# Transformer block: normalised biased multi-head attention plus an FP8 linear branch

A Trainium2 kernel in raw Bass, and a series of changes to it. Each change is traced through the code, then its result is given.

The kernel normalises x, turns it, and runs H heads through `over_heads`, with each engine working through its own instruction stream and ordered against the others by counted semaphores alone. For each head the tensor engine projects q, k and v from operands split into high and low parts, the scalar engine copies and exponentiates, the vector engine masks, reduces and forms low parts, and GPSIMD splits v and the weights (those for q, k and v from head 1 on). From head 1 on, q and k are turned in two steps: `turn_blocks` transposes 32×32 blocks of `qk_n` into `turned`, and `move_qk` on the sync queue sends those blocks to their places in `qk_raw`. `qk_hi` and `qk_lo` then read `qk_raw` into `qT_hi`, `kT_hi`, `qT_lo` and `kT_lo`. `turned` and `qk_raw` have two slots chosen by `k % 2`, and `blocks_turned`, `qk_moved` and `qk_split` count their handover, with NPAIR = 4 moves for each head.

## The inputs

The reference program's inputs, by name, type and shape:

~~~text
L0_attn_x: float32 [1, 1024, 256]
L0_attn_Wq: float32 [256, 2048]
L0_attn_Wk: float32 [256, 2048]
L0_attn_Wv: float32 [256, 2048]
L0_attn_Wproj: float32 [2048, 256]
L0_attn_q_rms_w: float32 [128]
L0_attn_k_rms_w: float32 [128]
L0_attn_subln_w: float32 [128]
L0_ffn_weight: float8_e4m3fn [256, 256]
L0_ffn_weight_scale: float32 []
L0_ffn_input_scale: bfloat16 []
~~~

## The kernel

This version passes the check below. Parts that the changes do not touch are left out, as marked.

~~~python
import numpy as np
import concourse.bass as bass
from concourse import mybir
from contextlib import ExitStack
def build_block(nc, x, wq, wk, wv, wproj, q_w, k_w, sub_w, ffn_w, ffn_ws, ffn_xs, out):
    f32, f32r, bf16 = mybir.dt.float32, mybir.dt.float32r, mybir.dt.bfloat16
    i32, u8 = mybir.dt.int32, mybir.dt.uint8
    ALU, ACT, AX = mybir.AluOpType, mybir.ActivationFunctionType, mybir.AxisListType
    P = 128
    T, C = x.shape[0], x.shape[1]
    D = q_w.shape[0]
    H = wq.shape[1] // D
    NT = T // P
    KT = C // P
    NPAIR = NT // 2
    EPS = 1e-5
    SCALE = float(D) ** -0.5
    BIG = 1e30
    E4M3_MAX = 448.0
    ORDER = [3, 4, 2, 5, 1, 6, 0, 7]
    GROUPS = [sorted(ORDER[:4], reverse=True), sorted(ORDER[4:], reverse=True)]
    RANK = {i: (g, GROUPS[g].index(i)) for g in range(2) for i in GROUPS[g]}
    CHUNKS = [[(j, min(j + 4, i + 1)) for j in range(0, i + 1, 4)] for i in ORDER]
    CHUNK0 = [sum(len(c) for c in CHUNKS[:s]) for s in range(NT + 1)]
    CPH = CHUNK0[NT]
    WIDE = 4
    NEEDS = [max(ORDER[:s + 1]) // 2 + 1 for s in range(NT)]
    def past(eng, sem, count):
        if not isinstance(count, int) or count > 0:
            eng.wait_ge(sem, count)
    ctx = ExitStack()
    with ctx:
        def sb(name, shape, dt=f32):
            return ctx.enter_context(nc.sbuf_tensor(name, shape, dt))
        def pb(name, shape, dt=f32):
            return ctx.enter_context(nc.psum_tensor(name, shape, dt))
        def sem(name):
            return ctx.enter_context(nc.semaphore(name))
        ident = sb("ident", [P, P])
        ident_b = sb("ident_b", [P, P], bf16)
        minus_half = sb("minus_half", [P, NT])
        slopes = sb("slopes", [P, H])
        dist = sb("dist", [P, T])
        acc = sb("acc", [P, NT, C])
        xT_hi = sb("xT_hi", [P, KT, T], f32r)
        xT_lo = sb("xT_lo", [P, KT, T], f32r)
        w_raw = sb("w_raw", [P, 2, KT, 3 * D])
        w_hi = sb("w_hi", [P, 2, KT, 3 * D], f32r)
        w_lo = sb("w_lo", [P, 2, KT, 3 * D], f32r)
        wp_raw = sb("wp_raw", [P, 2, C])
        wp_hi = sb("wp_hi", [P, 2, C], f32r)
        wp_lo = sb("wp_lo", [P, 2, C], f32r)
        stage = sb("stage", [P, 2, 2, 3 * D])
        squares = sb("squares", [P, 2, 2 * D])
        qk_ms = sb("qk_ms", [P, 2, 4])
        qk_r = sb("qk_r", [P, 2, 4])
        qk_n = sb("qk_n", [P, 2, 2, 2, D])
        turned = sb("turned", [P, 2, 4 * P])
        qk_raw = sb("qk_raw", [P, 2, 4 * P])
        qT_hi = sb("qT_hi", [P, 2, T], f32r)
        qT_lo = sb("qT_lo", [P, 2, T], f32r)
        kT_hi = sb("kT_hi", [P, 2, T], f32r)
        kT_lo = sb("kT_lo", [P, 2, T], f32r)
        v_hi = sb("v_hi", [P, 2, NT, D], f32r)
        v_lo = sb("v_lo", [P, 2, NT, D], f32r)
        bias = sb("bias", [P, 2, T])
        probs = sb("probs", [P, 2, T])
        neg_max = sb("neg_max", [P, 2, NT])
        row_sum = sb("row_sum", [P, 2, 2, 4])
        pT_hi = [sb(f"pT_hi{g}", [P, WIDE, 4 * P], f32r) for g in range(2)]
        pT_lo = [sb(f"pT_lo{g}", [P, WIDE, 4 * P], f32r) for g in range(2)]
        pT_hi_far = [sb(f"pT_hi_far{g}", [P, GROUPS[g][0] + 1 - WIDE, 2 * P], f32r) for g in range(2)]
        pT_lo_far = [sb(f"pT_lo_far{g}", [P, GROUPS[g][0] + 1 - WIDE, 2 * P], f32r) for g in range(2)]
        yT_hi = sb("yT_hi", [P, 2, 4 * P], f32r)
        yT_lo = sb("yT_lo", [P, 2, 4 * P], f32r)
        y_raw = sb("y_raw", [P, 2, 4 * P])
        y_sq = sb("y_sq", [P, 4 * P])
        y_ms = sb("y_ms", [P, 2, 4])
        y_el2 = sb("y_el2", [P, 2, 4])
        y_r = sb("y_r", [P, 2, 4])
        q_col = sb("q_col", [P, 4])
        stats = sb("stats", [P, NT, 6])
        mean_var = sb("mean_var", [P, NT, 2])
        rstd = sb("rstd", [P, NT])
        xs_b = sb("xs_b", [P, 1], bf16)
        ffn_s = sb("ffn_s", [P, 4])
        w8 = sb("w8", [P, KT, C], mybir.dt.from_np(np.dtype("uint8")))
        wb = sb("wb", [P, KT, C], bf16)
        w8T = sb("w8T", [P, KT, C], bf16)
        xqT = sb("xqT", [P, KT, P], bf16)
        x_u = sb("x_u", [P, KT * P])
        x_m = sb("x_m", [P, KT * P])
        score_big = pb("score_big", [P, 1024])
        score_small = pb("score_small", [P, 512])
        pT_ps = [pb(f"pT_ps{b}", [P, 512]) for b in range(2)]
        yT_ps = pb("yT_ps", [P, 512])
        qkv_ps = pb("qkv_ps", [P, 512])
# ... lines 98 to 123 left out
        ffn_ready = sem("ffn_ready")
        ffn_added = sem("ffn_added")
        qkv_ready = sem("qkv_ready")
        qkv_read = sem("qkv_read")
        qk_squared = sem("qk_squared")
        qk_meansq = sem("qk_meansq")
        qk_normed = sem("qk_normed")
        qk_summed = sem("qk_summed")
        qk_r_ready = sem("qk_r_ready")
        w_hi_done = sem("w_hi_done")
        wp_scaled = sem("wp_scaled")
        wp_hi_done = sem("wp_hi_done")
        wq_col_ready = sem("wq_col_ready")
        qkT_ready = sem("qkT_ready")
        qkT_hi_done = sem("qkT_hi_done")
        v_hi_done = sem("v_hi_done")
        v_split = sem("v_split")
        bias_ready = sem("bias_ready")
        scores_ready = sem("scores_ready")
        scores_masked = sem("scores_masked")
        probs_ready = sem("probs_ready")
        pT_ready = sem("pT_ready")
        pT_hi_done = sem("pT_hi_done")
        pT_split = sem("pT_split")
        yT_ready = sem("yT_ready")
        y_hi_done = sem("y_hi_done")
        y_squared = sem("y_squared")
        y_split = sem("y_split")
        y_copied = sem("y_copied")
        y_turned = sem("y_turned")
        y_summed = sem("y_summed")
        y_meaned = sem("y_meaned")
        el2_ready = sem("el2_ready")
        y_normed = sem("y_normed")
        proj_ready = sem("proj_ready")
        proj_added = sem("proj_added")
        blocks_turned = sem("blocks_turned")
        qk_moved = [sem(f"qk_moved{b}") for b in range(2)]
        qk_split = sem("qk_split")
        stored = sem("stored")
        block = ctx.enter_context(nc.Block())
        wq_v = wq.rearrange("(k p) (h d) -> p k h d", p=P, d=D)
        wk_v = wk.rearrange("(k p) (h d) -> p k h d", p=P, d=D)
        wv_v = wv.rearrange("(k p) (h d) -> p k h d", p=P, d=D)
        wp_v = wproj.rearrange("(h p) c -> p h c", p=P)
        x_v = x.rearrange("(t p) c -> p t c", p=P)
        out_v = out.rearrange("(t p) c -> p t c", p=P)
        def over_heads(eng, body):
            body(0, 0, None, 0)
            body(1, 1, 0, 1)
            with eng.Fori(1, H // 2 - 1) as pair:
                body(pair * 2, 0, pair, None)
                body(pair * 2 + 1, 1, None, pair + 1)
            body(H - 2, 0, NT - 1, None)
            body(H - 1, 1, None, None)
        def scale_qk(eng, h, k):
            eng.tensor_tensor(
                qk_n[:, k % 2], stage_of(h, k)[:, :, 0:2 * D].rearrange("p t (a d) -> p t a d", d=D),
                qk_r[:, k % 2, :].rearrange("p (t a) -> p t a", a=2).unsqueeze(3).broadcast_to([P, 2, 2, D]),
                ALU.mult).then_inc(qk_normed, 1)
        w8T_ps = misc[:, :].bitcast(bf16)
        WARM_UP = 24
        KEEP_WARM = 10
        def qkv_bank(h, k):
            return yT_ps if isinstance(h, int) and k % 2 and (h == 0 or h == 1 and k <= 5) else qkv_ps
        def xT_bank(n):
            return (pT_ps[0][:, :], pT_ps[1][:, :], misc[:, :], score_small[:, :])[n]
        def first_ps(k):
            return (score_big[:, 0:4 * P], score_big[:, 4 * P:8 * P], misc[:, :], pT_ps[1][:, :])[k]
        def stage_of(h, k):
            if isinstance(h, int) and h == 0 and k >= 2:
                room = (turned if k == 2 else qk_raw)[:, :, :].rearrange("p b n -> p (b n)")
                return room[:, 0:6 * D].rearrange("p (t n) -> p t n", t=2)
            return stage[:, k % 2]
        def squares_of(h, k):
            if isinstance(h, int) and h == 0 and k % 2:
                return y_raw[:, 0, :].rearrange("p (t n) -> p t n", t=2)
            return squares[:, :, :]
        def bias_xn(t):
            return bias[:, t // 4, (t % 4) * C:(t % 4 + 1) * C]
        def is_last(h):
            return isinstance(h, int) and h == H - 1
        def is_first(h):
            return isinstance(h, int) and h == 0
        def has_head(h):
            return not (isinstance(h, int) and h >= H)
        def ss_ps(h, g):
            if is_last(h):
                return qkv_ps[:, :] if g == 0 else score_big[:, 4 * P:8 * P]
            return misc[:, :] if g == 0 else yT_ps[:, :]
        def proj_ps(h, g, half):
            if is_last(h):
                return (score_small[:, :], score_big[:, 0:4 * P], qkv_ps[:, :], misc[:, :])[2 * g + half]
            return (misc[:, :], yT_ps[:, :], qkv_ps[:, :], misc[:, :])[2 * g + half]
        def pT_at(near, far, g, a, b):
            return near[g][:, a:b, :] if b <= WIDE else far[g][:, a - WIDE:b - WIDE, :]
        def by_block(ap):
            return ap.rearrange("p (t a c) -> p t a c", t=2, a=4)
        def moved(k, which):
            return qk_raw[:, k % 2, :].rearrange("p (a t w c) -> p t w a c", a=4, t=2, w=2)[:, :, which]
        def score_at(i):
            w = (i + 1) * P
            if i < 4:
                return score_small, 0, [(0, w)]
            if w == 640:
                return score_big, 128, [(0, 384), (384, 640)]
            return score_big, 0, [(0, 512), (512, w)]
        @block.sync
        def _(sp):
            for n in range(4):
                quarter = slice(n * NT // 4, (n + 1) * NT // 4)
                sp.dma_start(acc[:, quarter, :], x_v[:, quarter, :]).then_inc(x_loaded[n], 16)
            def load_w(h, par):
                for n, w in enumerate((wq_v, wk_v, wv_v)):
                    sp.dma_start(w_raw[:, par, :, n * D:(n + 1) * D], w[:, :, h, :]).then_inc(w_loaded[par], 16)
            def load_wp(h, par):
                sp.dma_start(wp_raw[:, par, :], wp_v[:, h, :]).then_inc(wp_loaded[par], 16)
            def move_qk(h, k):
                m = NPAIR * (h - 1) + k
                sp.wait_ge(blocks_turned, m + 1)
                sp.nop(nofuse=True)
                sp.wait_ge(qk_split, m + NPAIR - 1)
                sp.nop(nofuse=True)
                if isinstance(h, int) and h == 1 and k < 2:
                    sp.wait_ge(v_split, NPAIR)
                    sp.wait_ge(qk_normed, NPAIR)
                for a in range(4):
                    for b in range(4):
                        sp.dma_start(qk_raw[32 * b:32 * b + 32, k % 2, a * P:(a + 1) * P],
                                     turned[32 * a:32 * a + 32, k % 2, b * P:(b + 1) * P]).then_inc(qk_moved[k % 2], 16)
            load_w(0, 0)
            load_w(1, 1)
            load_wp(0, 0)
            def head(h, par, tile, after):
                if has_head(h + 2):
                    sp.wait_ge(w_split, h + 1)
                    load_w(h + 2, par)
                if not is_last(h):
                    past(sp, wp_split, h)
                    load_wp(h + 1, 1 - par)
                    for k in range(NPAIR):
                        move_qk(h + 1, k)
            over_heads(sp, head)
            for g in range(2):
                for n, i in enumerate(GROUPS[g]):
                    if n % 2 == 0:
                        sp.wait_ge(proj_added, 4 * (H - 1) + 2 * g + n // 2 + 1)
                    sp.dma_start(out_v[:, i, :], acc[:, i, :]).then_inc(stored, 16)
            sp.wait_ge(stored, 16 * NT)
        @block.gpsimd
        def _(pool):
            steps = [0]
            def link(ins):
                steps[0] += 1
                ins.then_inc(pool_step, 1)
                pool.wait_ge(pool_step, steps[0])
            def then_x(ins, t, step):
                ins.then_inc(x_stepped, 1)
                pool.wait_ge(x_stepped, t * 3 + step)
                pool.nop(nofuse=True)
            pool.memset(minus_half[:, :], -0.5)
            link(pool.memset(ident[:, :], 0.0))
            pool.affine_select(out=ident[:, :], in_=ident[:, :], compare_op=ALU.not_equal, fill=1.0, base=0,
                               pattern=[[-1, P]], channel_multiplier=1).then_inc(const_ready, 1)
            pool.wait_ge(const_ready, 1)
            pool.tensor_copy(ident_b[:, :], ident[:, :]).then_inc(const_ready, 1)
            for h in range(H):
                pool.memset(slopes[:, h:h + 1], float(np.float32(2.0 ** (-0.5 * (h + 1)))))
            link(pool.iota(dist[:, :], pattern=[[-1, T]], base=T - P, channel_multiplier=1,
                           allow_small_or_imprecise_dtypes=True))
            pool.affine_select(out=dist[:, :], in_=dist[:, :], compare_op=ALU.is_ge, fill=BIG, base=T - P,
                               pattern=[[-1, T]], channel_multiplier=1).then_inc(const_ready, 1)
# ... lines 296 to 299 left out
            def split_w(h, par):
                pool.wait_ge(w_loaded[par], 48 * (h // 2 + 1) if isinstance(h, int) else (h - par) * 24 + 48)
                past(pool, qkv_ready, (h - 1) * NT)
                pool.nop(nofuse=True)
                pool.tensor_copy(w_hi[:, par], w_raw[:, par]).then_inc(w_hi_done, 1)
                pool.wait_ge(w_hi_done, h + 1)
                pool.tensor_tensor(w_lo[:, par], w_raw[:, par], w_hi[:, par].bitcast(f32),
                                   ALU.subtract).then_inc(w_split, 1)
            def split_wp(h, par):
                pool.wait_ge(wp_loaded[par], 16 * (h // 2 + 1) if isinstance(h, int) else (h - par) * 8 + 16)
                past(pool, proj_ready, (h - 1) * 4)
                pool.nop(nofuse=True)
                pool.tensor_scalar(wp_raw[:, par], wp_raw[:, par], q_col[:, 3:4], None,
                                   ALU.mult).then_inc(wp_scaled, 1)
                pool.wait_ge(wp_scaled, h + 1)
                pool.nop(nofuse=True)
                pool.tensor_copy(wp_hi[:, par], wp_raw[:, par]).then_inc(wp_hi_done, 1)
                pool.wait_ge(wp_hi_done, h + 1)
                pool.tensor_tensor(wp_lo[:, par], wp_raw[:, par], wp_hi[:, par].bitcast(f32),
                                   ALU.subtract).then_inc(wp_split, 1)
            def norm_qk(h, k):
                n = NPAIR * h + k
                pool.wait_ge(qk_meansq, n + 1)
                pool.tensor_tensor(qk_r[:, k % 2, :], qk_ms[:, k % 2, :], minus_half[:, 0:4],
# ... lines 324 to 327 left out
                if isinstance(h, int) and h == 1 and k < 2:
                    pool.wait_ge(qkT_ready, NPAIR - 1 + k)
                else:
                    pool.wait_ge(blocks_turned, n - NPAIR - 1)
                scale_qk(pool, h, k)
            def split_v(h, par, k):
                n = NPAIR * h + k
                pool.wait_ge(qkv_read, 2 * n + 2)
                past(pool, yT_ready, 2 * (h - 1))
                pool.nop(nofuse=True)
                v = stage_of(h, k)[:, :, 2 * D:3 * D]
                pool.tensor_copy(v_hi[:, par, 2 * k:2 * k + 2, :], v).then_inc(v_hi_done, 1)
                pool.wait_ge(v_hi_done, n + 1)
                pool.nop(nofuse=True)
                pool.tensor_tensor(v_lo[:, par, 2 * k:2 * k + 2, :], v, v_hi[:, par, 2 * k:2 * k + 2, :].bitcast(f32),
                                   ALU.subtract).then_inc(v_split, 1)
            def clip_x(t):
                tokens = slice(t * P, (t + 1) * P) if isinstance(t, int) else bass.ds(t * P, P)
                flat = x_u[:, :].rearrange("p (k t) -> p k t", t=P)
                then_x(pool.tensor_tensor(flat, xT_hi[:, :, tokens].bitcast(f32), xT_lo[:, :, tokens].bitcast(f32), ALU.add), t, 1)
                then_x(pool.tensor_scalar(x_u[:, :], x_u[:, :], ffn_s[:, 1:2], 1.0, ALU.mult, ALU.mult), t, 2)
                pool.tensor_scalar(x_u[:, :], x_u[:, :], E4M3_MAX, -E4M3_MAX, ALU.min, ALU.max).then_inc(x_clipped, 1)
            def round_x(t):
                pool.wait_ge(x_step_ready, t + 1)
                past(pool, ffn_ready, t)
                pool.nop(nofuse=True)
                then_x(pool.tensor_tensor(x_u[:, :], x_u[:, :], x_m[:, :], ALU.add), t, 3)
                pool.tensor_tensor(xqT[:, :, :].rearrange("p k t -> p (k t)"), x_u[:, :], x_m[:, :],
                                   ALU.subtract).then_inc(xq_ready, 1)
            def norm_y(h, g):
                pool.wait_ge(y_meaned, 2 * h + g + 1)
                pool.tensor_tensor(y_r[:, g, :], y_ms[:, g, :], minus_half[:, 0:4], ALU.pow).then_inc(y_normed, 1)
# ... lines 360 to 365 left out
            norm_qk(0, 3)
            for k in range(NPAIR):
                split_v(0, 0, k)
            pool.wait_ge(small_loaded, 80)
# ... lines 370 to 401 left out
        def _(pe):
            def product(dst, a_hi, a_lo, b_hi, b_lo, start=True, stop=True):
                pe.matmul(dst, a_hi, b_hi, start=start, stop=False)
                pe.matmul(dst, a_hi, b_lo, start=False, stop=False)
                return pe.matmul(dst, a_lo, b_hi, start=False, stop=stop)
            def project(h, par, k):
                if k == 0:
                    pe.wait_ge(w_split, h + 1)
                past(pe, qkv_read, NT * h + k - (1 if isinstance(h, int) and (h == 0 or h == 1 and k <= 6) else 0))
                if k == 0 and not (isinstance(h, int) and h <= 2):
                    pe.wait_ge(proj_added, 4 * (h - 3) + 3)
                for kt in range(KT):
                    at = (slice(None), kt, slice(k * P, (k + 1) * P))
                    last = product(qkv_bank(h, k)[:, 0:3 * D], xT_hi[at], xT_lo[at], w_hi[:, par, kt], w_lo[:, par, kt],
                                   start=kt == 0, stop=kt == KT - 1)
                last.then_inc(qkv_ready, 1)
            def transpose_first(k):
                pe.wait_ge(qk_normed, k + 1)
                for a in range(2):
                    for t in range(2):
                        last = pe.transpose(first_ps(k)[:, (2 * a + t) * P:(2 * a + t + 1) * P],
                                            qk_n[:, k % 2, t, a, :], ident[:, :])
                last.then_inc(qkT_ready, 1)
            def score(h, par, s):
                i, n = ORDER[s], NT * h + s
                if s == 0 or NEEDS[s] > NEEDS[s - 1]:
                    pe.wait_ge(qk_split, NPAIR * h + NEEDS[s])
                past(pe, scores_masked, n - 1)
                ps, at, parts = score_at(i)
                q = (slice(None), par, slice(i * P, (i + 1) * P))
                for a, b in parts:
                    last = product(ps[:, at + a:at + b], qT_hi[q], qT_lo[q], kT_hi[:, par, a:b], kT_lo[:, par, a:b])
                last.then_inc(scores_ready, 1)
            def transpose_probs(h, s):
                pe.wait_ge(probs_ready, NT * h + s + 1)
                for k, (a, b) in enumerate(CHUNKS[s]):
                    c = CPH * h + CHUNK0[s] + k
                    ps = pT_ps[(CHUNK0[s] + k) % 2]
                    past(pe, pT_split, c - 1)
                    if is_first(h) and s == 1 and k == 0:
                        pe.wait_ge(qk_split, NPAIR)
                    for j in range(a, b):
                        last = pe.transpose(ps[:, (j - a) * P:(j - a + 1) * P],
                                            probs[:, s % 2, j * P:(j + 1) * P], ident[:, :])
                    last.then_inc(pT_ready, 1)
            def attend(h, par, g, half):
# ... lines 448 to 450 left out
                if half == 0:
                    pe.wait_ge(pT_split, CPH * h + CHUNK0[4 * (g + 1)])
                    pe.wait_ge(v_split, NPAIR * h + GROUPS[g][0] // 2 + 1)
                    past(pe, y_split, 2 * h + g)
                    if g == 0:
                        past(pe, y_squared, 2 * h)
                    if g == 0 and is_first(h):
                        pe.wait_ge(qkv_read, NT + 6)
# ... lines 459 to 504 left out
            def transpose_x(n):
                half, kt = n // KT, n % KT
                pe.wait_ge(xn_ready, 4 * half + 4)
                for t in range(4):
                    last = pe.transpose(xT_bank(n)[:, t * P:(t + 1) * P],
                                        bias_xn(4 * half + t)[:, kt * P:(kt + 1) * P], ident[:, :])
                last.then_inc(xT_ready, 1)
            def warm(count):
                for _ in range(count):
                    pe.matmul(score_big[:, 0:4 * P], ident_b[:, :], ident_b[:, :].unsqueeze(1).broadcast_to([P, 4, P]),
                              start=True, stop=True)
            def transpose_w8():
                pe.wait_ge(wb_ready, 1)
                pe.wait_ge(qk_split, NPAIR)
                for o in range(KT):
                    for i in range(KT):
                        last = pe.transpose(w8T_ps[:, (i * KT + o) * P:(i * KT + o + 1) * P],
                                            wb[:, o, i * P:(i + 1) * P], ident_b[:, :])
                last.then_inc(w8T_ready, 1)
            def ffn(h, t):
                pe.wait_ge(xq_ready, t + 1)
                pe.wait_ge(y_split, 2 * h)
                for kt in range(KT):
                    last = pe.matmul(yT_ps[:, 0:C], xqT[:, kt, :], w8T[:, kt, :], start=kt == 0, stop=kt == KT - 1)
                last.then_inc(ffn_ready, 1)
# ... lines 530 to 597 left out
                    if s == 7 and not first:
                        project_out(h - 1, 1 - par, 1, 1)
                    transpose_probs(h, s)
                    if s == 7 and first:
                        transpose_w8()
                    if s == 7 and has_head(h + 2):
                        project(h + 2, par, 0)
            over_heads(pe, head)
            turn_y(H - 1, 0)
            project_out(H - 1, 1, 0, 0)
            project_out(H - 1, 1, 0, 1)
            attend(H - 1, 1, 1, 0)
            attend(H - 1, 1, 1, 1)
            turn_y(H - 1, 1)
            project_out(H - 1, 1, 1, 0)
            project_out(H - 1, 1, 1, 1)
        @block.scalar
        def _(act):
            def copy_qkv(h, k):
                n, pair = NT * h + k, NPAIR * h + k // 2
                act.wait_ge(qkv_ready, n + 1)
                if k % 2 == 0 and not is_first(h):
                    last = k // 2 + 1 if isinstance(h, int) and h == 1 and k <= 2 else pair - 1
                    act.wait_ge(v_split, last)
                    act.wait_ge(qk_normed, last)
                act.activation(stage_of(h, k // 2)[:, k % 2, :], qkv_bank(h, k)[:, 0:3 * D], ACT.Copy).then_inc(qkv_read, 1)
            def square_qk(h, k):
                n = NPAIR * h + k
                act.wait_ge(qkv_read, 2 * n + 2)
                past(act, qk_meansq, n - (1 if is_first(h) else 0))
                act.activation(squares_of(h, k), stage_of(h, k)[:, :, 0:2 * D], ACT.Square).then_inc(qk_squared, 1)
            def first_hi(k):
                act.wait_ge(qkT_ready, k + 1)
                at = slice(2 * k * P, (2 * k + 2) * P)
                act.activation(qT_hi[:, 0, at], first_ps(k)[:, 0:2 * P], ACT.Copy, scale=q_col[:, 2:3])
                act.activation(kT_hi[:, 0, at], first_ps(k)[:, 2 * P:4 * P], ACT.Copy).then_inc(qkT_hi_done, 1)
            def qk_hi(h, par, k):
                act.wait_ge(qk_moved[k % 2], 256 * (2 * (h - 1) + k // 2 + 1))
                at = slice(2 * k * P, (2 * k + 2) * P)
                act.activation(by_block(qT_hi[:, par, at]), moved(k, 0), ACT.Copy, scale=q_col[:, 2:3])
                act.activation(by_block(kT_hi[:, par, at]), moved(k, 1), ACT.Copy).then_inc(qkT_hi_done, 1)
            def exps(h, par, s):
                i, n = ORDER[s], NT * h + s
                g, r = RANK[i]
                act.wait_ge(scores_masked, n + 1)
                act.activation(probs[:, s % 2, 0:(i + 1) * P], probs[:, s % 2, 0:(i + 1) * P], ACT.Exp,
                               bias=neg_max[:, par, s:s + 1], scale=-1.0,
                               accum_out=row_sum[:, par, g, r:r + 1]).then_inc(probs_ready, 1)
            def probs_hi(h, s):
                g, r = RANK[ORDER[s]]
                for k, (a, b) in enumerate(CHUNKS[s]):
                    act.wait_ge(pT_ready, CPH * h + CHUNK0[s] + k + 1)
                    act.activation(pT_at(pT_hi, pT_hi_far, g, a, b)[:, :, r * P:(r + 1) * P],
                                   pT_ps[(CHUNK0[s] + k) % 2][:, 0:(b - a) * P].rearrange("p (j t) -> p j t", t=P),
                                   ACT.Copy).then_inc(pT_hi_done, 1)
            def y_out(h, g):
                act.wait_ge(yT_ready, 2 * h + g + 1)
                act.activation(y_raw[:, g, :], yT_ps[:, :], ACT.Copy).then_inc(y_copied, 1)
                act.activation(yT_hi[:, g, :], yT_ps[:, :], ACT.Copy).then_inc(y_hi_done, 1)
            def square_y(h, g):
                act.wait_ge(y_turned, 2 * h + g + 1)
                past(act, y_summed, 2 * h + g)
                act.activation(y_sq[:, :], ss_ps(h, g), ACT.Square).then_inc(y_squared, 1)
            def make_bias(h, par):
                past(act, scores_masked, NT * (h - 1))
                act.activation(bias[:, par, :], dist[:, :], ACT.Copy, scale=slopes[:, bass.ds(h, 1)]
                               ).then_inc(bias_ready, 1)
            act.dma_start(q_col[:, 0:1], q_w).then_inc(small_loaded, 16)
            act.dma_start(q_col[:, 1:2], k_w).then_inc(small_loaded, 16)
            act.dma_start(q_col[:, 3:4], sub_w).then_inc(small_loaded, 16)
            act.dma_start(xs_b[:, :], ffn_xs.broadcast_to([P, 1])).then_inc(small_loaded, 16)
            act.dma_start(ffn_s[:, 2:3], ffn_ws.broadcast_to([P, 1])).then_inc(small_loaded, 16)
            act.dma_start(w8[:, :, :], ffn_w.rearrange("(k p) i -> p k i", p=P)).then_inc(w8_loaded, 16)
            act.wait_ge(w_loaded[0], 48)
            act.activation(w_hi[:, 0], w_raw[:, 0], ACT.Copy).then_inc(w_hi_done, 1)
            def round_xT(n):
                half, kt = n // KT, n % KT
                act.wait_ge(xT_ready, n + 1)
                act.activation(xT_hi[:, kt, half * 512:(half + 1) * 512], xT_bank(n),
                               ACT.Copy).then_inc(xT_hi_done, 1)
# ... lines 678 to 764 left out
                        probs_hi(h, 6)
                        exps(h, par, 7)
                        if first:
                            act.wait_ge(wb_ready, 1)
                        y_out(h, 0)
                        if not last:
                            qk_hi(h + 1, 1 - par, 2)
                        if first:
                            act.wait_ge(w8T_ready, 1)
                            act.activation(w8T[:, :, :].rearrange("p k o -> p (k o)"), w8T_ps[:, 0:KT * C],
                                           ACT.Copy).then_inc(w8T_read, 1)
            over_heads(act, head)
            probs_hi(H - 1, NT - 1)
            square_y(H - 1, 0)
            y_out(H - 1, 1)
            square_y(H - 1, 1)
        @block.vector
        def _(dve):
            steps = [0]
            def link(ins):
                steps[0] += 1
                ins.then_inc(dve_step, 1)
                dve.wait_ge(dve_step, steps[0])
            def mean_squares(h, k):
                n = NPAIR * h + k
                dve.wait_ge(qk_squared, n + 1)
                past(dve, qk_normed, n - 1)
                dve.tensor_reduce(qk_ms[:, k % 2, :], squares_of(h, k).rearrange("p t (a d) -> p (t a) d", d=D),
                                  AX.X, ALU.add).then_inc(qk_summed, 1)
                dve.wait_ge(qk_summed, n + 1)
                dve.tensor_scalar(qk_ms[:, k % 2, :], qk_ms[:, k % 2, :], 1.0 / D, EPS,
                                  ALU.mult, ALU.add).then_inc(qk_meansq, 1)
            def turn_blocks(h, k):
                m = NPAIR * (h - 1) + k
                dve.wait_ge(qk_normed, m + NPAIR + 1)
                if isinstance(h, int) and h == 1 and k < 2:
                    dve.wait_ge(v_split, NPAIR - 1)
                past(dve, qk_moved[k % 2], 256 * (2 * (h - 1) + k // 2))
                dve.nop(nofuse=True)
                dve.transpose(turned[:, k % 2, :].rearrange("p (b n c) -> p b n c", b=4, n=4),
                              qk_n[:, k % 2].rearrange("p t a (b c) -> p b (t a) c", b=4)).then_inc(blocks_turned, 1)
            def first_lo(k):
                dve.wait_ge(qkT_hi_done, k + 1)
                at = slice(2 * k * P, (2 * k + 2) * P)
                dve.scalar_tensor_tensor(qT_lo[:, 0, at], first_ps(k)[:, 0:2 * P], q_col[:, 2:3],
                                         qT_hi[:, 0, at].bitcast(f32), ALU.mult, ALU.subtract)
                dve.tensor_tensor(kT_lo[:, 0, at], first_ps(k)[:, 2 * P:4 * P], kT_hi[:, 0, at].bitcast(f32),
                                  ALU.subtract).then_inc(qk_split, 1)
            def qk_lo(h, par, k):
                dve.wait_ge(qkT_hi_done, NPAIR * h + k + 1)
                at = slice(2 * k * P, (2 * k + 2) * P)
                for t in range(2):
                    dve.scalar_tensor_tensor(by_block(qT_lo[:, par, at])[:, t], moved(k, 0)[:, t], q_col[:, 2:3],
                                             by_block(qT_hi[:, par, at].bitcast(f32))[:, t], ALU.mult, ALU.subtract)
                dve.tensor_tensor(by_block(kT_lo[:, par, at]), moved(k, 1), by_block(kT_hi[:, par, at].bitcast(f32)),
                                  ALU.subtract).then_inc(qk_split, 1)
            def mask(h, par, s):
                i, n = ORDER[s], NT * h + s
                ps, at, _ = score_at(i)
                w = (i + 1) * P
                dve.wait_ge(scores_ready, n + 1)
                if s == 0:
                    dve.wait_ge(bias_ready, h + 1)
                s2, h2 = (s - 2, h) if s >= 2 else (s - 2 + NT, h - 1)
                past(dve, pT_ready, CPH * h2 + CHUNK0[s2 + 1])
                dve.nop(nofuse=True)
                dve.tensor_tensor_reduce(out=probs[:, s % 2, 0:w], in0=ps[:, at:at + w],
                                         in1=bias[:, par, (NT - 1 - i) * P:(NT - 1 - i) * P + w],
                                         scale=1.0, scalar=3.0e38, op0=ALU.add, op1=ALU.min,
                                         accum_out=neg_max[:, par, s:s + 1]).then_inc(scores_masked, 1)
            def probs_lo(h, s):
                g, r = RANK[ORDER[s]]
                for k, (a, b) in enumerate(CHUNKS[s]):
                    dve.wait_ge(pT_hi_done, CPH * h + CHUNK0[s] + k + 1)
                    dve.tensor_tensor(pT_at(pT_lo, pT_lo_far, g, a, b)[:, :, r * P:(r + 1) * P],
                                      pT_ps[(CHUNK0[s] + k) % 2][:, 0:(b - a) * P].rearrange("p (j t) -> p j t", t=P),
                                      pT_at(pT_hi, pT_hi_far, g, a, b)[:, :, r * P:(r + 1) * P].bitcast(f32),
                                      ALU.subtract).then_inc(pT_split, 1)
            def y_lo(h, g):
                dve.wait_ge(y_hi_done, 2 * h + g + 1)
                dve.tensor_tensor(yT_lo[:, g, :], yT_ps[:, :], yT_hi[:, g, :].bitcast(f32),
                                  ALU.subtract).then_inc(y_split, 1)
            def y_mean(h, par, g):
                dve.scalar_tensor_tensor(y_el2[:, g, :], row_sum[:, par, g, :], EPS, row_sum[:, par, g, :],
                                         ALU.mult, ALU.mult).then_inc(el2_ready, 1)
                dve.wait_ge(y_squared, 2 * h + g + 1)
                dve.tensor_reduce(y_ms[:, g, :], y_sq[:, :].rearrange("p (r d) -> p r d", d=D),
                                  AX.X, ALU.add).then_inc(y_summed, 1)
                dve.wait_ge(el2_ready, 2 * h + g + 1)
                dve.wait_ge(y_summed, 2 * h + g + 1)
                dve.scalar_tensor_tensor(y_ms[:, g, :], y_ms[:, g, :], 1.0 / D, y_el2[:, g, :],
                                         ALU.mult, ALU.add).then_inc(y_meaned, 1)
            def add_out(h, g, half):
                dve.wait_ge(proj_ready, 4 * h + 2 * g + half + 1)
                dve.wait_ge(y_normed, 2 * h + g + 1)
                for r in (2 * half, 2 * half + 1):
                    t = GROUPS[g][r]
                    last = dve.scalar_tensor_tensor(acc[:, t, :], proj_ps(h, g, half)[:, (r % 2) * C:(r % 2 + 1) * C],
                                                    y_r[:, g, r:r + 1], acc[:, t, :], ALU.mult, ALU.add)
                last.then_inc(proj_added, 1)
            def tiles_of(half):
                return range(half * NT // 2, (half + 1) * NT // 2)
            def moments(half):
                for t in tiles_of(half):
                    if t % 2 == 0:
                        dve.wait_ge(x_loaded[t // 2], 16)
                    last = dve.bn_stats(stats[:, t, :], acc[:, t, :])
                link(last)
            def variances(half):
                for t in tiles_of(half):
                    last = dve.bn_aggr(mean_var[:, t, :], stats[:, t, :])
                link(last)
                at = slice(tiles_of(half)[0], tiles_of(half)[-1] + 1)
                dve.tensor_scalar(rstd[:, at], mean_var[:, at, 1], EPS, None, ALU.add).then_inc(var_ready, 1)
            def normed(half):
                dve.wait_ge(rstd_ready, half + 1)
                for t in tiles_of(half):
                    dve.tensor_scalar(bias_xn(t), acc[:, t, :], mean_var[:, t, 0:1], rstd[:, t:t + 1],
                                      ALU.subtract, ALU.mult).then_inc(xn_ready, 1)
            def split_xT(n):
                half, kt = n // KT, n % KT
                at = slice(half * 512, (half + 1) * 512)
                dve.wait_ge(xT_hi_done, n + 1)
                dve.tensor_tensor(xT_lo[:, kt, at], xT_bank(n), xT_hi[:, kt, at].bitcast(f32),
                                  ALU.subtract).then_inc(xT_read, 1)
            def step_of_x(t):
                dve.wait_ge(x_clipped, t + 1)
                dve.tensor_scalar(x_m[:, :].bitcast(i32), x_u[:, :].bitcast(i32), 0x7F800000, None,
                                  ALU.bitwise_and).then_inc(x_masked, 1)
                dve.wait_ge(x_masked, t + 1)
                dve.tensor_scalar(x_m[:, :], x_m[:, :], 2.0 ** -6, 1.5 * 2.0 ** 20, ALU.max,
                                  ALU.mult).then_inc(x_step_ready, 1)
            code, sign, mag = y_raw[:, 0, :].bitcast(i32), y_raw[:, 0, :], y_raw[:, 1, :]
            wide = wb[:, :, :].rearrange("p k i -> p (k i)")
            def decode_w8(s):
                if s == 0:
                    dve.wait_ge(w8_loaded, 16)
                    dve.wait_ge(qk_meansq, NPAIR)
                    link(dve.tensor_copy(code, w8[:, :, :].rearrange("p k i -> p (k i)")))
                if s == 1:
# ... lines 905 to 916 left out
            def norm_first(k):
                dve.wait_ge(qk_r_ready, k + 1)
                past(dve, qkT_ready, k - 1)
                scale_qk(dve, 0, k)
            moments(0)
# ... lines 922 to 948 left out
            def add_ffn(t):
                dve.wait_ge(ffn_ready, t + 1)
                rows = acc[:, t, :] if isinstance(t, int) else acc[:, bass.ds(t, 1), :].rearrange("p t c -> p (t c)")
                dve.scalar_tensor_tensor(rows, yT_ps[:, 0:C], ffn_s[:, 3:4], rows, ALU.mult, ALU.add
                                         ).then_inc(ffn_added, 1)
            def head(h, par, tile, after):
                first, last = is_first(h), is_last(h)
                for s in range(NT):
# ... lines 957 to 982 left out
                    if s == 3:
# ... lines 984 to 987 left out
                        if tile is not None:
                            dve.wait_ge(ffn_added, tile + 1)
                            dve.nop(nofuse=True)
                        if not first:
                            add_out(h - 1, 0, 0)
# ... lines 993 to 1043 left out
def kernel(L0_attn_x, L0_attn_Wq, L0_attn_Wk, L0_attn_Wv, L0_attn_Wproj, L0_attn_q_rms_w, L0_attn_k_rms_w,
# ... lines 1045 to 1059 left out
    for name, a in shaped.items():
        a = np.ascontiguousarray(a)
        arrays["in_" + name] = a
        aps[name] = nc.dram_tensor("in_" + name, a.shape, mybir.dt.from_np(a.dtype), kind="ExternalInput").ap()
    rows, cols = shaped["x"].shape
    out = nc.dram_tensor("out", (rows, cols), mybir.dt.float32, kind="ExternalOutput").ap()
# ... lines 1066 to 1069 left out
~~~

## The check

Each version is built for the chip and then run in the instruction-level simulator with its race detector on. The run must end, and the outputs must be finite and agree with the reference within bounds. A version can fail by a data race (a PSUM bank conflict among them), a semaphore race, a deadlock, NaN or inf, wrong values, a read of memory that it has not written, or a refusal by the build. The simulator fills memory that was never written with NaN and refuses most reads of bytes that still belong to an earlier tile.

## Change 1, to the kernel above

~~~diff
--- before.py
+++ after.py
@@ -57,6 +57,7 @@
         qk_n = sb("qk_n", [P, 2, 2, 2, D])
         turned = sb("turned", [P, 2, 4 * P])
         qk_raw = sb("qk_raw", [P, 2, 4 * P])
+        passed = [nc.dram_tensor(f"passed{b}", (P, 4 * P), f32, kind="Internal").ap() for b in range(2)]
         qT_hi = sb("qT_hi", [P, 2, T], f32r)
         qT_lo = sb("qT_lo", [P, 2, T], f32r)
         kT_hi = sb("kT_hi", [P, 2, T], f32r)
@@ -158,6 +159,7 @@
         proj_ready = sem("proj_ready")
         proj_added = sem("proj_added")
         blocks_turned = sem("blocks_turned")
+        qk_put = sem("qk_put")
         qk_moved = [sem(f"qk_moved{b}") for b in range(2)]
         qk_split = sem("qk_split")
         stored = sem("stored")
@@ -242,15 +244,19 @@
                 m = NPAIR * (h - 1) + k
                 sp.wait_ge(blocks_turned, m + 1)
                 sp.nop(nofuse=True)
+                past(sp, qk_moved[k % 2], 64 * (2 * (h - 1) + k // 2))
+                sp.nop(nofuse=True)
+                sp.dma_start(passed[k % 2], turned[:, k % 2, :]).then_inc(qk_put, 16)
+                sp.wait_ge(qk_put, 16 * (m + 1))
+                sp.nop(nofuse=True)
                 sp.wait_ge(qk_split, m + NPAIR - 1)
                 sp.nop(nofuse=True)
                 if isinstance(h, int) and h == 1 and k < 2:
                     sp.wait_ge(v_split, NPAIR)
                     sp.wait_ge(qk_normed, NPAIR)
-                for a in range(4):
-                    for b in range(4):
-                        sp.dma_start(qk_raw[32 * b:32 * b + 32, k % 2, a * P:(a + 1) * P],
-                                     turned[32 * a:32 * a + 32, k % 2, b * P:(b + 1) * P]).then_inc(qk_moved[k % 2], 16)
+                for b in range(4):
+                    sp.dma_start(qk_raw[32 * b:32 * b + 32, k % 2, :].rearrange("i (a r) -> i a r", a=4),
+                                 passed[k % 2].rearrange("(a i) (b r) -> b i a r", a=4, b=4)[b]).then_inc(qk_moved[k % 2], 16)
             load_w(0, 0)
             load_w(1, 1)
             load_wp(0, 0)
@@ -632,7 +638,7 @@
                 act.activation(qT_hi[:, 0, at], first_ps(k)[:, 0:2 * P], ACT.Copy, scale=q_col[:, 2:3])
                 act.activation(kT_hi[:, 0, at], first_ps(k)[:, 2 * P:4 * P], ACT.Copy).then_inc(qkT_hi_done, 1)
             def qk_hi(h, par, k):
-                act.wait_ge(qk_moved[k % 2], 256 * (2 * (h - 1) + k // 2 + 1))
+                act.wait_ge(qk_moved[k % 2], 64 * (2 * (h - 1) + k // 2 + 1))
                 at = slice(2 * k * P, (2 * k + 2) * P)
                 act.activation(by_block(qT_hi[:, par, at]), moved(k, 0), ACT.Copy, scale=q_col[:, 2:3])
                 act.activation(by_block(kT_hi[:, par, at]), moved(k, 1), ACT.Copy).then_inc(qkT_hi_done, 1)
@@ -799,7 +805,7 @@
                 dve.wait_ge(qk_normed, m + NPAIR + 1)
                 if isinstance(h, int) and h == 1 and k < 2:
                     dve.wait_ge(v_split, NPAIR - 1)
-                past(dve, qk_moved[k % 2], 256 * (2 * (h - 1) + k // 2))
+                past(dve, qk_put, 16 * (m - 1))
                 dve.nop(nofuse=True)
                 dve.transpose(turned[:, k % 2, :].rearrange("p (b n c) -> p b n c", b=4, n=4),
                               qk_n[:, k % 2].rearrange("p t a (b c) -> p b (t a) c", b=4)).then_inc(blocks_turned, 1)
~~~

The change replaces the sixteen block copies of `move_qk` with one store of `turned` to a DRAM buffer `passed` and four loads into `qk_raw`, and resets the wait counts. Two things are to be checked: whether `passed[k % 2]` is stored only after the four loads of its previous use have landed, and whether `turn_blocks` overwrites `turned[:, k % 2]` only once `qk_put` shows its previous store complete.

Moves run as m = 0, 1, 2, … on the sync queue, and j = `2 * (h - 1) + k // 2` counts the earlier moves of the same parity. Each gave `qk_moved[k % 2]` four increments of 16, so 64·j is all that can stand there before this store, and `past(sp, qk_moved[k % 2], ...)` asks for exactly that. Every earlier reader of `passed[k % 2]` has landed. `qk_hi` waits for 64·(j + 1), which move m + 2 cannot fill, because its own store waits for the same count. Load b takes row 32a + i, column 128b + r to row 32b + i, column 128a + r, the mapping of the sixteen copies.

`turned[:, k % 2]` was last read by store m - 2. Each store is awaited by `sp.wait_ge(qk_put, 16 * (m + 1))` before the next is issued, so 16·(m - 1) means that stores 0 to m - 2 are complete. For m = 0 and 1 no store precedes and nothing is awaited on `qk_put`. The wait closes no circle: store m - 2 needs `blocks_turned` only at m - 1, and the old wait needed the later loads of move m - 2.

Verdict: it passes the check.

Result: the version passed the check.

## Change 2, on top of change 1

~~~diff
--- before.py
+++ after.py
@@ -160,7 +160,7 @@
         proj_added = sem("proj_added")
         blocks_turned = sem("blocks_turned")
         qk_put = sem("qk_put")
-        qk_moved = [sem(f"qk_moved{b}") for b in range(2)]
+        qk_moved = sem("qk_moved")
         qk_split = sem("qk_split")
         stored = sem("stored")
         block = ctx.enter_context(nc.Block())
@@ -243,20 +243,16 @@
             def move_qk(h, k):
                 m = NPAIR * (h - 1) + k
                 sp.wait_ge(blocks_turned, m + 1)
-                sp.nop(nofuse=True)
-                past(sp, qk_moved[k % 2], 64 * (2 * (h - 1) + k // 2))
-                sp.nop(nofuse=True)
+                past(sp, qk_moved, 64 * (m - 1))
                 sp.dma_start(passed[k % 2], turned[:, k % 2, :]).then_inc(qk_put, 16)
                 sp.wait_ge(qk_put, 16 * (m + 1))
-                sp.nop(nofuse=True)
                 sp.wait_ge(qk_split, m + NPAIR - 1)
-                sp.nop(nofuse=True)
                 if isinstance(h, int) and h == 1 and k < 2:
                     sp.wait_ge(v_split, NPAIR)
                     sp.wait_ge(qk_normed, NPAIR)
                 for b in range(4):
                     sp.dma_start(qk_raw[32 * b:32 * b + 32, k % 2, :].rearrange("i (a r) -> i a r", a=4),
-                                 passed[k % 2].rearrange("(a i) (b r) -> b i a r", a=4, b=4)[b]).then_inc(qk_moved[k % 2], 16)
+                                 passed[k % 2].rearrange("(a i) (b r) -> b i a r", a=4, b=4)[b]).then_inc(qk_moved, 16)
             load_w(0, 0)
             load_w(1, 1)
             load_wp(0, 0)
@@ -638,7 +634,7 @@
                 act.activation(qT_hi[:, 0, at], first_ps(k)[:, 0:2 * P], ACT.Copy, scale=q_col[:, 2:3])
                 act.activation(kT_hi[:, 0, at], first_ps(k)[:, 2 * P:4 * P], ACT.Copy).then_inc(qkT_hi_done, 1)
             def qk_hi(h, par, k):
-                act.wait_ge(qk_moved[k % 2], 64 * (2 * (h - 1) + k // 2 + 1))
+                act.wait_ge(qk_moved, 64 * (NPAIR * (h - 1) + k + 1))
                 at = slice(2 * k * P, (2 * k + 2) * P)
                 act.activation(by_block(qT_hi[:, par, at]), moved(k, 0), ACT.Copy, scale=q_col[:, 2:3])
                 act.activation(by_block(kT_hi[:, par, at]), moved(k, 1), ACT.Copy).then_inc(qkT_hi_done, 1)
~~~

The change replaces the two `qk_moved` semaphores with one counted over all moves, and removes the four `sp.nop` calls from `move_qk`. Two things are to be checked: whether `qk_moved` reaches the count that `qk_hi` awaits only when that move's own four loads have landed, and whether every wait in `move_qk` still holds back the DMA after it without the nops between.

The loads of move m are issued after `sp.wait_ge(qk_put, 16 * (m + 1))`, the full count of store m. That store spans 128 partitions, so it runs on all 16 DMA engines. By the Trainium skill's page "DMA: Bandwidth & Descriptors", each engine's increment lands only after every earlier write of that engine. The loads of move m - 1 went out earlier on the same queue, so their data and increments are in, and `qk_moved` stands at exactly 64·m. The 64·(m + 1) of `qk_hi` therefore needs all four loads of move m, and move m + 1 adds nothing until they have landed.

Waits run in the sync engine's own stream before it dispatches the next DMA, and a nop carries no count. `blocks_turned` at m + 1 stands ahead of the store. So does `past(sp, qk_moved, 64 * (m - 1))`, which covers the loads of move m - 2 from the same `passed` buffer. `qk_put`, and `qk_split` at m + 3, raised from m = 2 on by the `qk_lo` of move m - 2, stand ahead of the loads into `qk_raw`.

Verdict: it passes the check.

Result: the version passed the check.

## Change 3, to the kernel above

~~~diff
--- before.py
+++ after.py
@@ -632,7 +632,7 @@
                 act.activation(qT_hi[:, 0, at], first_ps(k)[:, 0:2 * P], ACT.Copy, scale=q_col[:, 2:3])
                 act.activation(kT_hi[:, 0, at], first_ps(k)[:, 2 * P:4 * P], ACT.Copy).then_inc(qkT_hi_done, 1)
             def qk_hi(h, par, k):
-                act.wait_ge(qk_moved[k % 2], 256 * (2 * (h - 1) + k // 2 + 1))
+                act.wait_ge(qk_moved[k % 2], 64 * (2 * (h - 1) + k // 2 + 1))
                 at = slice(2 * k * P, (2 * k + 2) * P)
                 act.activation(by_block(qT_hi[:, par, at]), moved(k, 0), ACT.Copy, scale=q_col[:, 2:3])
                 act.activation(by_block(kT_hi[:, par, at]), moved(k, 1), ACT.Copy).then_inc(qkT_hi_done, 1)
~~~

The change lowers the count that `qk_hi` awaits on `qk_moved[k % 2]` from 256 to 64 per move. Two things are to be checked: whether the awaited count is reached only after all sixteen copies of that move into `qk_raw` have landed, and whether `qk_lo`, which waits on `qkT_hi_done` alone, reads `qk_raw` only after those copies are complete.

`move_qk` still issues sixteen copies, four values of `a` by four of `b`, each with `.then_inc(qk_moved[k % 2], 16)`, so a move adds 256. For h = 1, k = 0 `qk_hi` now awaits 64 on `qk_moved[0]`, which any four of the sixteen can supply. No wait separates the copies, and the Trainium skill's DMA page says that data of a later DMA may land before that of an earlier one and that an intermediate count does not tell which bytes are in. Even the first four issued would fill only `a` = 0, while `moved(k, 0)` and `moved(k, 1)` read all four `a` blocks on all 128 partitions. The wait has no single meaning, and that is a semaphore race. At k = 2 it asks for 128, which move 0 alone can exceed before move 2 is issued.

`qk_lo` waits for `qkT_hi_done` at `NPAIR * h + k + 1`, raised by the second activation of `qk_hi`. That activation follows the same short wait, so `qk_lo` inherits the gap and may also read blocks of `qk_raw` still in flight.

Verdict: it fails with a semaphore race.

Result: the version failed with a semaphore race.

~~~text
SemaphoreRace: Activation (I-3062) waits for semaphore $167 qk_moved0 >= 64, which can be met by SP (I-74) (incremented it to 16), SP (I-75) (incremented it to 32), SP (I-76) (incremented it to 48), SP (I-77) (incremented it to 64) and also by SP (I-79) (incremented it to 96), SP (I-80) (incremented it to 112), SP (I-81) (incremented it to 128), SP (I-82) (incremented it to 144): on hardware the wait may pass after either.
~~~
